# A change to a kernel

A Trainium2 kernel in raw Bass. Each change is traced through the code before it is run; then its result is given, and at the end why.

## The inputs

From the reference program:

~~~python
kernel_name = 'mk_adaln_attn_ffn_d1_seqx_r4_7d7228'
~~~

The reference program's inputs, by name, type and shape:

~~~text
x: float32 [4, 512, 256]
cond_512: float32 [4, 128]
L0_cond_down_project: float32 [256, 64]
L0_cond_down_gamma: float32 [128, 64]
L0_cond_down_beta: float32 [128, 64]
L0_cond_up_project: float32 [64, 256]
L0_cond_up_gamma: float32 [128, 256]
L0_cond_up_beta: float32 [128, 256]
L0_attn_Wp: float32 [256, 40]
L0_attn_bp: float32 [40]
L0_attn_Wv: float32 [256, 256]
L0_attn_Wo: float32 [256, 256]
L0_cond2_W_dec: float32 [128, 7710]
L0_cond2_b_dec: float32 [7710]
L0_cond2_V: float32 [30, 256]
L0_ffn_gate_w: float32 [8, 256]
L0_ffn_expert_w: float32 [8, 256, 256]
~~~

## The kernel

This version passes the check below.

~~~python
from contextlib import ExitStack
import concourse.bass as bass
from concourse import mybir
F32 = mybir.dt.float32
ALU = mybir.AluOpType
ACT = mybir.ActivationFunctionType
AX_X = mybir.AxisListType.X
P = 128
B, T, D = 4, 512, 256
TT = T // P
DC = D // P
HD = 64
H, DEPTH = 8, 5
DH = D // H
NF = 2 ** DEPTH
HG = 4
NG = H // HG
K = 30
KP = 32
E = 8
CW = 2 * P
U_COLS = D * K // 4
U_PIECE = U_COLS // 4
ROWS = 2 * CW
WARM = 8
PAIRS = [(g, 0, ((0, 0, 256), (1, 128, 128)), True, True, True) for g in range(NG)]
for _g in range(NG):
    PAIRS += [(_g, 1, ((0, 256, 256), (1, 256, 256)), False, True, False),
              (_g, 1, ((2, 256, 256), (3, 384, 128)), True, False, True)]
BP = len(PAIRS)
ALL = B * BP
BC = 2 * NG
def pair(p):
    return p // BP, PAIRS[p % BP]
def chunk(p):
    return sum(pair(i)[1][5] for i in range(p))
def width(p):
    return sum(n for _, _, n in pair(p)[1][2])
def masks(p):
    return sum(pair(i)[1][3] for i in range(p + 1))
def opening(p):
    return pair(p)[1][1] == 1 and pair(p)[1][4]
def adds(p):
    return sum(opening(i) for i in range(p + 1))
ALL_T, FIRST, SECOND = (0, 1, 2, 3), (0, 1), (2, 3)
def part(b, ts):
    return 1 if ts == FIRST else b + 2
def scaler(s):
    return "scalar" if s[2] == 0 and s[3] != SECOND else "vector"
def features(b, ts):
    return [("bias", b, ts), ("tanh", b, ts), ("feat", b, ts)]
PROLOGUE = [("gdn", (0,)), ("gup", 0), ("down", 0), ("gdn", (1, 2, 3)), ("up", 0, 0), ("up", 0, 1), ("gup", 1),
            ("VL", 0, 0), ("VL", 0, 1), *features(0, FIRST), ("VL", 0, 2), ("VL", 0, 3), ("bias", 0, SECOND),
            ("phi", 0, 0, FIRST), ("phi", 0, 1, FIRST), ("tanh", 0, SECOND), ("scores", 0), ("feat", 0, SECOND),
            ("down", 1)]
EARLY_BANK = {("gdn", (0,)): 0, ("gup", 0): 1, ("down", 0): 2, ("gdn", (1, 2, 3)): 3, ("up", 0, 0): 4, ("up", 0, 1): 5,
              ("gup", 1): 0, ("VL", 0, 0): 1, ("VL", 0, 1): 2, ("VL", 0, 2): 4, ("VL", 0, 3): 5,
              ("phi", 0, 0, FIRST): 1, ("phi", 0, 1, FIRST): 2}
def after_scores(b):
    n1, prv = b + 1, b - 1
    gaps = [[] for _ in range(BP)]
    if n1 < B:
        gaps[0] += [("up", n1, 0), ("up", n1, 1)]
        gaps[4] += [("phi", n1, 0, ALL_T), ("phi", n1, 1, ALL_T)]
    if b == 0:
        gaps[0] = [("phi", b, 0, SECOND), ("phi", b, 1, SECOND)] + gaps[0]
        gaps[1] += [("U", 1)]
        gaps[2] += [("VL", n1, 2), ("VL", n1, 3)]
        gaps[3] += [("U", 3)]
        gaps[5] += [("gup", 3), ("Uadd",)]
    elif n1 < B:
        gaps[0] += [("WoU",)] if b == 1 else []
        gaps[1] += [("zs", prv, ALL_T), ("zo", prv, 0), ("zo", prv, 1), ("VL", n1, 0), ("VL", n1, 1)]
        gaps[2] += [("VL", n1, 2), ("VL", n1, 3)]
    else:
        gaps[1] += [("zs", prv, ALL_T), ("zo", prv, 0), ("zo", prv, 1)]
        gaps[4] += [("zs", b, FIRST), ("zo", b, 0)]
    if prv >= 0:
        gaps[3] += [("zoT", prv, 0), ("zoT", prv, 1)]
    return gaps
def after_context(b):
    n1, n2, prv = b + 1, b + 2, b - 1
    gaps = [[] for _ in range(BP)]
    if b == 0:
        gaps[0] += [("U", 0)]
        gaps[1] += [("VL", n1, 0), ("VL", n1, 1)]
        gaps[2] += features(n1, ALL_T) + [("U", 2)]
        gaps[3] += [("Q",), ("gup", n2)]
        gaps[4] += [("G", 0), ("ubT",)]
        gaps[5] += [("G", 1), ("down", n2)]
    else:
        gaps[0] += [("zT", prv, ALL_T)]
        gaps[3] += [("out", prv, 0)]
        gaps[4] += [("out", prv, 1)]
        gaps[5] += [("out", prv, 2)]
    if b >= 1 and n1 < B:
        gaps[2] += features(n1, ALL_T)
    if prv >= 1:
        gaps[1] += [("out", prv - 1, 3)]
    if b >= 1 and n2 < B:
        gaps[5] += [("down", n2)]
    if b == B - 1:
        gaps[2] += [("zT", b, FIRST)]
        gaps[5] = [("zoT", b, 0), ("out", prv, 2), ("out", prv, 3)]
    return gaps
ORDER = list(PROLOGUE)
for _b in range(B):
    for _i, (_a, _c) in enumerate(zip(after_scores(_b), after_context(_b))):
        _p = _b * BP + _i
        if _p + 1 < ALL:
            ORDER += [("scores", _p + 1)]
        ORDER += _a + [("context", _p)]
        ORDER += _c
        if _p + 1 < ALL and opening(_p + 1):
            ORDER += [("add", _p + 1)]
ORDER += [("zT", B - 1, SECOND), ("out", B - 1, 0), ("zs", B - 1, SECOND), ("zo", B - 1, 1),
          ("out", B - 1, 1), ("zoT", B - 1, 1), ("out", B - 1, 2), ("out", B - 1, 3)]
NO_BANK = ("scores", "context", "add", "bias", "tanh", "feat", "Uadd", "zo")
EARLY = 6
WORK, _turns, _late = {}, [0] * EARLY, 0
for _n, _s in enumerate(s for s in ORDER if s[0] not in NO_BANK):
    if _s in EARLY_BANK:
        _k = EARLY_BANK[_s]
    else:
        _k, _late = 1 - _late % 2, _late + 1
    WORK[_s] = (_n, _k, _turns[_k])
    _turns[_k] += 1
EARLY_TURNS = [sum(k == i for k in EARLY_BANK.values()) for i in range(EARLY)]
def build(nc, x_tr, first, lift, vl, mix, bp, W_dec, b_dec, expert_tr, out_tr):
    with ExitStack() as ctx:
        def sb(name, shape, dt=F32):
            return ctx.enter_context(nc.sbuf_tensor(name, shape, dt))
        def ps(name, shape, dt=F32):
            return ctx.enter_context(nc.psum_tensor(name, shape, dt))
        def sem(name):
            return ctx.enter_context(nc.semaphore(name))
        first_sb = sb("first_sb", [P, KP + 2 * HD + DC * HD])
        cond_c = first_sb[:, 0:KP]
        gam_dn = first_sb[:, KP:KP + 2 * HD]
        dproj = first_sb[:, KP + 2 * HD:].rearrange("p (c h) -> p c h", c=DC)
        lift_sb = sb("lift_sb", [P, 3 * D])
        gam_up = lift_sb[:, 0:2 * D]
        uproj = lift_sb[:, 2 * D:3 * D]
        w_vl = sb("w_vl", [P, DC, D + H * DEPTH])
        mix_sb = sb("mix_sb", [P, 2 * DC * D + D + DC * P + DC * E])
        wo = mix_sb[:, 0:DC * D].rearrange("p (c n) -> p c n", c=DC)
        wo_t = mix_sb[:, DC * D:2 * DC * D].rearrange("p (c n) -> p c n", c=DC)
        v4 = mix_sb[:, 2 * DC * D:2 * DC * D + D]
        wt = mix_sb[:, 2 * DC * D + D:]
        bp_b = sb("bp_b", [P, H * DEPTH])
        wdec = sb("wdec", [P, (D + 1) * K])
        bdec = sb("bdec", [P, DC, K])
        bdec_row = sb("bdec_row", [B, K])
        ex_t = sb("ex_t", [P, E, DC, D])
        ident = sb("ident", [P, P])
        level = sb("level", [P, HG, NF])
        level_d = sb("level_d", [P, HG * NF])
        rootc = sb("rootc", [P, 1])
        ones = sb("ones", [P, DH])
        rank8 = sb("rank8", [P, TT, E])
        cond_b = sb("cond_b", [P, B, P])
        w_dn = sb("w_dn", [P, B, DC, HD])
        w_up = sb("w_up", [P, B, D])
        u_row = sb("u_row", [P, U_COLS + K])
        u_raw = sb("u_raw", [P, DC, B, K])
        u_w = sb("u_w", [P, DC, B, KP])
        ub_row = sb("ub_row", [B, TT, KP])
        ub_col = sb("ub_col", [P, B])
        wo_u = sb("wo_u", [P, DC, B * KP])
        q_bd = sb("q_bd", [P, TT, E])
        tiles = sb("tiles", [P, 2, HG, CW])
        gexp = sb("gexp", [P, 2, D])
        x_t = sb("x_t", [P, B, DC, T])
        act_t = sb("act_t", [P, T // 2])
        h_t = sb("h_t", [P, DC, T])
        v_sb = sb("v_sb", [P, 2, TT, D + H * DEPTH])
        logit = sb("logit", [P, TT, H * DEPTH])
        sign = sb("sign", [P, TT * H, DEPTH])
        feat = sb("feat", [P, TT * H, NF])
        phi_t = sb("phi_t", [P, 2, NG, T])
        prob = sb("prob", [P, 2, HG, ROWS])
        rden = sb("rden", [P, CW])
        ctx_t = sb("ctx_t", [P, 2, NG, T])
        z_t = sb("z_t", [P, P])
        z_nat = sb("z_nat", [P, TT, KP])
        smax = sb("smax", [P, TT])
        kmax = sb("kmax", [P, TT])
        hit = sb("hit", [P, TT, E])
        key = sb("key", [P, TT, E])
        pick = sb("pick", [P, TT, E])
        zo = sb("zo", [P, TT, E, KP])
        zo_t = sb("zo_t", [P, 2, T])
        u_dram = nc.dram_tensor("u_scratch", (B, D * K), F32, kind="Internal").ap()
        s_ps = ps("s_ps", [P, HG, ROWS])
        c_ps = [ps(f"c_ps{i}", [P, 2 * CW]) for i in range(2)]
        work = [ps(f"work{i}", [P, T]) for i in range(2)]
        work += [s_ps[:, h, :] for h in range(HG)]
        ld_first, ld_lift, ld_vl, ld_bp, ld_mix, ld_wdec, ld_bdec, ld_ex = [
            sem("ld_" + n) for n in ("first", "lift", "vl", "bp", "mix", "wdec", "bdec", "ex")]
        ld_x = [sem(f"ld_x{b}") for b in range(B)]
        ident_ready = sem("ident_ready")
        consts = sem("consts")
        wide_ready = sem("wide_ready")
        rootc_ready = sem("rootc_ready")
        filled = sem("filled")
        emptied = [sem(f"emptied{i}") for i in range(EARLY)]
        logit_ready = sem("logit_ready")
        sign_ready = sem("sign_ready")
        feat_ready = sem("feat_ready")
        scored = sem("scored")
        exped = sem("exped")
        masked = sem("masked")
        summed = sem("summed")
        added = sem("added")
        ctx_ready = sem("ctx_ready")
        u_stored = sem("u_stored")
        u_moved = sem("u_moved")
        u_ready = sem("u_ready")
        zo_ready = sem("zo_ready")
        chain_v = sem("chain_v")
        chain_p = sem("chain_p")
        stored = sem("stored")
        def full(eng, step):
            eng.wait_ge(filled, WORK[step][0] + 1)
        def done(eng, step):
            eng.wait_ge(emptied[WORK[step][1]], WORK[step][2] + 1)
        def bank(step):
            return work[WORK[step][1]]
        def empty(step):
            return emptied[WORK[step][1]]
        block = ctx.enter_context(nc.Block())
        @block.sync
        def _(sp):
            sp.dma_start(first_sb[:], first).then_inc(ld_first, 16)
            sp.dma_start(x_t[:, 0], x_tr[0].rearrange("(c p) t -> p c t", p=P)).then_inc(ld_x[0], 16)
            sp.dma_start(w_vl[:], vl.rearrange("p (c n) -> p c n", c=DC)).then_inc(ld_vl, 16)
            sp.dma_start(x_t[:, 1], x_tr[1].rearrange("(c p) t -> p c t", p=P)).then_inc(ld_x[1], 16)
            sp.dma_start(wdec[:], W_dec).then_inc(ld_wdec, 16)
            sp.dma_start(mix_sb[:], mix).then_inc(ld_mix, 16)
            sp.dma_start(ex_t[:], expert_tr.rearrange("e (c p) f -> p e c f", p=P)).then_inc(ld_ex, 16)
            for b in range(2, B):
                sp.dma_start(x_t[:, b], x_tr[b].rearrange("(c p) t -> p c t", p=P)).then_inc(ld_x[b], 16)
            for s in ORDER:
                if s == ("U", 3):
                    done(sp, s)
                    for j in range(4):
                        sp.dma_start(u_dram[:, U_COLS * j:U_COLS * (j + 1)], u_row[KP * j:KP * j + B, 0:U_COLS]
                                     ).then_inc(u_stored, 16)
                    sp.wait_ge(u_stored, 16 * 4)
                    for c in range(DC):
                        sp.dma_start(u_raw[:, c], u_dram[:, P * K * c:P * K * (c + 1)].rearrange(
                            "b (p k) -> p b k", k=K)).then_inc(u_moved, 16)
                elif s[0] == "out":
                    _, b, i = s
                    c, half = i % DC, slice(CW * (i // DC), CW * (i // DC + 1))
                    done(sp, s)
                    sp.dma_start(out_tr[b, P * c:P * (c + 1), half], x_t[:, b, c, half]).then_inc(stored, 16)
            sp.wait_ge(stored, 16 * TT * B)
        @block.gpsimd
        def _(pool):
            nc.gpsimd.memset(ident[:], 0.0).then_inc(chain_p, 1)
            pool.wait_ge(chain_p, 1)
            nc.gpsimd.affine_select(out=ident[:], in_=ident[:], compare_op=ALU.not_equal, fill=1.0, base=0,
                                    pattern=[[-1, P]], channel_multiplier=1).then_inc(ident_ready, 1)
            for m in range(DEPTH + 1):
                lo, hi = (0, 1) if m == 0 else (2 ** (m - 1), 2 ** m)
                c = (2.0 ** (1 - max(m, 1)) - 2.0 ** -DEPTH) / DEPTH
                nc.gpsimd.memset(level[:, :, lo:hi], c ** 0.5)
            for e in range(E):
                nc.gpsimd.memset(rank8[:, :, e:e + 1], float(E - e))
            nc.gpsimd.memset(feat[:, :, 0:1], 1.0)
            nc.gpsimd.memset(ones[:], 1.0)
            nc.gpsimd.memset(q_bd[:], 0.0)
            nc.gpsimd.memset(u_w[:], 0.0)
            nc.gpsimd.memset(ub_row[:], 0.0).then_inc(consts, 1)
            pool.dma_start(bp_b[:], bp.rearrange("(a n) -> a n", a=1).broadcast_to([P, H * DEPTH])
                           ).then_inc(ld_bp, 16)
            pool.dma_start(bdec[:], b_dec[0:D * K].rearrange("(c p k) -> p c k", p=P, k=K)).then_inc(ld_bdec, 16)
            pool.dma_start(bdec_row[:], b_dec[D * K:].rearrange("(a k) -> a k", a=1).broadcast_to([B, K])
                           ).then_inc(ld_bdec, 16)
            for s in ORDER:
                if s[0] == "scores" and pair(s[1])[1][3]:
                    p = s[1]
                    pool.wait_ge(exped, p + 1)
                    tri = prob[:, p % 2].rearrange("p h (s q) -> p h s q", s=2)[:, :, :, 0:P]
                    nc.gpsimd.affine_select(out=tri, in_=tri, compare_op=ALU.is_ge, fill=0.0, base=0,
                                            pattern=[[0, HG], [0, 2], [1, P]], channel_multiplier=-1
                                            ).then_inc(masked, 1)
                elif s[0] == "zo" and s[1] < B - 1:
                    _, b, hf = s
                    done(pool, ("zs", b, ALL_T))
                    for t in (2 * hf, 2 * hf + 1):
                        ins = nc.gpsimd.tensor_tensor(zo[:, t], z_nat[:, t:t + 1, :].broadcast_to([P, E, KP]),
                                                      pick[:, t, :].unsqueeze(2).broadcast_to([P, E, KP]), ALU.mult)
                    ins.then_inc(zo_ready, 1)
        @block.scalar
        def _(act):
            act.dma_start(lift_sb[:], lift).then_inc(ld_lift, 16)
            for s in ORDER:
                if s[0] == "scores":
                    p = s[1]
                    act.wait_ge(scored, p + 1)
                    if p >= 2:
                        act.wait_ge(summed, p - 1)
                        if opening(p - 2):
                            act.wait_ge(added, adds(p - 2))
                    nc.scalar.activation(prob[:, p % 2, :, 0:width(p)], s_ps[:, :, 0:width(p)], ACT.Exp
                                         ).then_inc(exped, 1)
                elif s[0] == "down":
                    full(act, s)
                    nc.scalar.activation(act_t[:], bank(s)[:, 0:T // 2], ACT.Relu).then_inc(empty(s), 1)
                elif s[0] == "VL":
                    _, b, t = s
                    full(act, s)
                    nc.scalar.copy(v_sb[:, b % 2, t, :], bank(s)[:, 0:D + H * DEPTH]).then_inc(empty(s), 1)
                elif s[0] == "tanh":
                    _, b, ts = s
                    act.wait_ge(logit_ready, part(b, ts))
                    if b >= 1:
                        act.wait_ge(feat_ready, part(b, ts) - 1)
                    nc.scalar.activation(sign[:, H * ts[0]:H * (ts[-1] + 1)],
                                         logit[:, ts[0]:ts[-1] + 1].rearrange("p t (h l) -> p (t h) l", l=DEPTH),
                                         ACT.Tanh, scale=0.5).then_inc(sign_ready, 1)
                elif s[0] == "phi" and scaler(s) == "scalar":
                    _, b, g, ts = s
                    tok = slice(P * ts[0], P * (ts[-1] + 1))
                    if b == 0:
                        act.wait_ge(rootc_ready, 1)
                    full(act, s)
                    nc.scalar.activation(phi_t[:, b % 2, g, tok], bank(s)[:, tok], ACT.Copy, scale=rootc[:]
                                         ).then_inc(empty(s), 1)
                elif s[0] == "zT":
                    _, b, ts = s
                    rows = slice(KP * ts[0], KP * (ts[-1] + 1))
                    if b == 0:
                        done(act, ("ubT",))
                    full(act, s)
                    nc.scalar.activation(z_t[rows, :], bank(s)[rows, 0:P], ACT.Identity, bias=ub_col[rows, b:b + 1]
                                         ).then_inc(empty(s), 1)
                elif s[0] == "zoT":
                    full(act, s)
                    nc.scalar.copy(zo_t[:, :, CW * s[2]:CW * (s[2] + 1)], bank(s)[:].rearrange("p (e t) -> p e t", e=2)
                                   ).then_inc(empty(s), 1)
        @block.vector
        def _(dve):
            links = [0]
            def link(ins):
                links[0] += 1
                ins.then_inc(chain_v, 1)
                dve.wait_ge(chain_v, links[0])
            def normalise(m):
                b, g, half = m // BC, m % NG, m % BC // NG
                if m >= 1:
                    dve.wait_ge(ctx_ready, m)
                link(nc.vector.reciprocal(rden[:], c_ps[m % 2][:, CW:2 * CW]))
                nc.vector.tensor_tensor(ctx_t[:, b % 2, g, CW * half:CW * (half + 1)], c_ps[m % 2][:, 0:CW], rden[:],
                                        ALU.mult).then_inc(ctx_ready, 1)
            dve.wait_ge(ld_first, 16)
            nc.vector.tensor_copy(cond_b[:], cond_c[:, 0:B].unsqueeze(2).broadcast_to([P, B, P])).then_inc(wide_ready, 1)
            dve.wait_ge(consts, 1)
            dve.wait_ge(ident_ready, 1)
            link(nc.vector.tensor_tensor(level_d[:], level[:].rearrange("p h f -> p (h f)"), ident[:], ALU.mult))
            nc.vector.reduce_sum(rootc[:], level_d[:], AX_X).then_inc(rootc_ready, 1)
            for s in ORDER:
                kind = s[0]
                if kind == "gdn":
                    g = bank(s)[:].rearrange("p (b n) -> p b n", b=B)
                    full(dve, s)
                    bs, n = slice(s[1][0], s[1][-1] + 1), len(s[1])
                    link(nc.vector.tensor_tensor(w_dn[:, bs], dproj[:].unsqueeze(1).broadcast_to([P, n, DC, HD]),
                                                 g[:, bs, 0:HD].unsqueeze(2).broadcast_to([P, n, DC, HD]), ALU.mult))
                    nc.vector.tensor_tensor(w_dn[:, bs], w_dn[:, bs],
                                            g[:, bs, HD:2 * HD].unsqueeze(2).broadcast_to([P, n, DC, HD]), ALU.add
                                            ).then_inc(empty(s), 1)
                elif kind == "gup":
                    b = s[1]
                    dve.wait_ge(ld_lift, 16)
                    full(dve, s)
                    link(nc.vector.tensor_tensor(w_up[:, b, :], uproj[:], bank(s)[:, 0:D], ALU.mult))
                    nc.vector.tensor_tensor(w_up[:, b, :], w_up[:, b, :], bank(s)[:, D:2 * D], ALU.add
                                            ).then_inc(empty(s), 1)
                elif kind == "up":
                    _, b, j = s
                    full(dve, s)
                    half = slice(T // 2 * j, T // 2 * (j + 1))
                    nc.vector.tensor_tensor(h_t[:, :, half], bank(s)[:].rearrange("p (c t) -> p c t", c=DC),
                                            x_t[:, b, :, half], ALU.add).then_inc(empty(s), 1)
                elif kind == "bias":
                    _, b, ts = s
                    span = slice(ts[0], ts[-1] + 1)
                    if ts == FIRST:
                        dve.wait_ge(ld_bp, 16)
                    if b >= 1:
                        dve.wait_ge(sign_ready, part(b, ts) - 1)
                    done(dve, ("VL", b, ts[-1]))
                    nc.vector.tensor_tensor(logit[:, span], v_sb[:, b % 2, span, D:],
                                            bp_b[:].unsqueeze(1).broadcast_to([P, len(ts), H * DEPTH]), ALU.add
                                            ).then_inc(logit_ready, 1)
                elif kind == "phi" and scaler(s) == "vector":
                    _, b, g, ts = s
                    tok = slice(P * ts[0], P * (ts[-1] + 1))
                    full(dve, s)
                    nc.vector.tensor_scalar(phi_t[:, b % 2, g, tok], bank(s)[:, tok], rootc[:], None, op0=ALU.mult
                                            ).then_inc(empty(s), 1)
                elif kind == "Q":
                    full(dve, s)
                    for j in range(TT):
                        ins = nc.vector.tensor_copy(q_bd[KP * j:KP * j + KP, j, :], bank(s)[KP * j:KP * j + KP, 0:E])
                    ins.then_inc(empty(s), 1)
                elif kind == "U":
                    m = s[1]
                    if m == 3:
                        dve.wait_ge(ld_bdec, 32)
                        full(dve, s)
                        nc.vector.tensor_tensor(ub_row[:, :, 0:K],
                                                bank(s)[0:B, U_PIECE:U_PIECE + K].unsqueeze(1).broadcast_to([B, TT, K]),
                                                bdec_row[:].unsqueeze(1).broadcast_to([B, TT, K]), ALU.add)
                    full(dve, s)
                    nc.vector.tensor_copy(u_row[:, U_PIECE * m:U_PIECE * (m + 1)], bank(s)[:, 0:U_PIECE]
                                          ).then_inc(empty(s), 1)
                elif kind == "ubT":
                    full(dve, s)
                    nc.vector.tensor_copy(ub_col[:], bank(s)[:, 0:B]).then_inc(empty(s), 1)
                elif kind == "Uadd":
                    dve.wait_ge(u_moved, 16 * DC)
                    for c in range(DC):
                        ins = nc.vector.tensor_tensor(u_w[:, c, :, 0:K], u_raw[:, c],
                                                      bdec[:, c:c + 1, :].broadcast_to([P, B, K]), ALU.add)
                    ins.then_inc(u_ready, 1)
                elif kind == "WoU":
                    full(dve, s)
                    nc.vector.tensor_copy(wo_u[:].rearrange("p c n -> p (c n)"), bank(s)[:, 0:DC * P]
                                          ).then_inc(empty(s), 1)
                elif kind == "G":
                    full(dve, s)
                    nc.vector.tensor_tensor(gexp[:, s[1], :], bank(s)[:, 0:D], v4[:], ALU.add
                                            ).then_inc(empty(s), 1)
                elif kind == "context":
                    p = s[1]
                    if pair(p)[1][5]:
                        dve.wait_ge(summed, p + 1)
                        normalise(chunk(p))
                elif kind == "add":
                    p = s[1]
                    both = prob[:, p % 2].rearrange("p h (s q) -> p h s q", s=2)
                    dve.wait_ge(exped, p + 1)
                    nc.vector.tensor_tensor(tiles[:, chunk(p) % 2], both[:, :, 0, :], both[:, :, 1, :], ALU.add
                                            ).then_inc(added, 1)
                elif kind == "zs":
                    _, b, ts = s
                    nt = len(ts)
                    span = slice(ts[0], ts[-1] + 1)
                    sc = bank(s)[:, P:P + nt * E].rearrange("p (t e) -> p t e", e=E)
                    full(dve, s)
                    if b >= 1:
                        dve.wait_ge(zo_ready, 2 * b)
                    nc.vector.tensor_copy(z_nat[:, span, :].rearrange("p t k -> p (t k)"), bank(s)[:, 0:KP * nt])
                    link(nc.vector.reduce_max(smax[:, span], sc, AX_X))
                    link(nc.vector.tensor_tensor(hit[:, span], sc,
                                                 smax[:, span].unsqueeze(2).broadcast_to([P, nt, E]), ALU.is_ge))
                    link(nc.vector.tensor_tensor(key[:, span], hit[:, span], rank8[:, span], ALU.mult))
                    link(nc.vector.reduce_max(kmax[:, span], key[:, span], AX_X))
                    nc.vector.tensor_tensor(pick[:, span], key[:, span],
                                            kmax[:, span].unsqueeze(2).broadcast_to([P, nt, E]),
                                            ALU.is_equal).then_inc(empty(s), 1)
                elif kind == "zo" and s[1] == B - 1:
                    _, b, hf = s
                    done(dve, ("zs", b, SECOND if hf else FIRST))
                    for t in (2 * hf, 2 * hf + 1):
                        ins = nc.vector.tensor_tensor(zo[:, t], z_nat[:, t:t + 1, :].broadcast_to([P, E, KP]),
                                                      pick[:, t, :].unsqueeze(2).broadcast_to([P, E, KP]), ALU.mult)
                    ins.then_inc(zo_ready, 1)
                elif kind == "out":
                    _, b, i = s
                    full(dve, s)
                    c, half = i % DC, slice(CW * (i // DC), CW * (i // DC + 1))
                    nc.vector.tensor_tensor(x_t[:, b, c, half], bank(s)[:, 0:CW], x_t[:, b, c, half], ALU.add
                                            ).then_inc(empty(s), 1)
                elif kind == "feat":
                    _, b, ts = s
                    rows = slice(H * ts[0], H * (ts[-1] + 1))
                    dve.wait_ge(sign_ready, part(b, ts))
                    if b >= 1:
                        full(dve, ("phi", b - 1, NG - 1, SECOND if b == 1 else ALL_T))
                    link(nc.vector.tensor_copy(feat[:, rows, 1:2], sign[:, rows, 0:1]))
                    for i in range(1, DEPTH):
                        n = 2 ** i
                        ins = nc.vector.tensor_tensor(feat[:, rows, n:2 * n], feat[:, rows, 0:n],
                                                      sign[:, rows, i:i + 1].broadcast_to([P, H * len(ts), n]),
                                                      ALU.mult)
                        if i < DEPTH - 1:
                            link(ins)
                    ins.then_inc(feat_ready, 1)
        @block.tensor
        def _(pe):
            def mm(o, w, r, start=True, stop=True):
                return nc.tensor.matmul(o, w, r, start=start, stop=stop, skip_group_check=True)
            def tiled(o, w, r, start, stop):
                for j in range(P // DH):
                    part = slice(DH * j, DH * (j + 1))
                    ins = mm(o[part], w[:, part], r, start=start, stop=stop)
                return ins
            def scores(p):
                b, (g, _, units, _, first, _) = pair(p)
                if p == 0:
                    for k in range(2, EARLY):
                        pe.wait_ge(emptied[k], EARLY_TURNS[k])
                else:
                    pe.wait_ge(exped, p)
                if p % BP < NG:
                    done(pe, ("phi", b, g, ALL_T if b else FIRST))
                elif b == 0 and first:
                    done(pe, ("phi", b, g, SECOND))
                for i, (kt, q0, n) in enumerate(units):
                    for h in range(HG):
                        rows = slice(NF * h, NF * (h + 1))
                        ins = mm(s_ps[:, h, CW * i:CW * i + n], phi_t[rows, b % 2, g, P * kt:P * (kt + 1)],
                                 phi_t[rows, b % 2, g, q0:q0 + n])
                ins.then_inc(scored, 1)
            def context(p):
                b, (g, half, units, diagonal, first, last) = pair(p)
                m = chunk(p)
                pe.wait_ge(exped, p + 1)
                if diagonal:
                    pe.wait_ge(masked, masks(p))
                if first and m >= 2:
                    pe.wait_ge(ctx_ready, m - 1)
                if p % BP == 0:
                    done(pe, ("VL", b, TT - 1))
                if half and last:
                    pe.wait_ge(added, adds(p))
                    for h in range(HG):
                        mm(c_ps[m % 2][DH * h:DH * (h + 1), CW:2 * CW], ones[:], tiles[:, m % 2, h, :],
                           start=False, stop=False)
                for i, (kt, q0, n) in enumerate(units):
                    lo = q0 % CW
                    for h in range(HG):
                        ins = mm(c_ps[m % 2][DH * h:DH * (h + 1), lo:lo + n],
                                 v_sb[:, b % 2, kt, DH * (HG * g + h):DH * (HG * g + h + 1)],
                                 prob[:, p % 2, h, CW * i:CW * i + n], start=(kt == 0), stop=(last and i == 1))
                    if half and first:
                        continue
                    for h in range(HG):
                        ins = mm(c_ps[m % 2][DH * h:DH * (h + 1), CW + lo:CW + lo + n], ones[:],
                                 prob[:, p % 2, h, CW * i:CW * i + n], start=False, stop=(last and i == 1))
                ins.then_inc(summed, 1)
            pe.wait_ge(ident_ready, 1)
            for _ in range(WARM):
                mm(c_ps[0][:, 0:P], ident[:], ident[:])
            for s in ORDER:
                kind = s[0]
                if kind == "scores":
                    scores(s[1])
                    continue
                if kind == "context":
                    if s[1] == 0:
                        pe.wait_ge(consts, 1)
                    context(s[1])
                    continue
                if kind in NO_BANK:
                    continue
                _, k, turn = WORK[s]
                o = bank(s)
                if turn:
                    pe.wait_ge(emptied[k], turn)
                if kind == "gdn":
                    pe.wait_ge(wide_ready, 1)
                    for b in s[1]:
                        ins = mm(o[:, P * b:P * (b + 1)], cond_b[:, b, :], gam_dn[:])
                elif kind == "gup":
                    if s[1] == 0:
                        pe.wait_ge(ld_lift, 16)
                    ins = mm(o[:], cond_b[:, s[1], :], gam_up[:])
                elif kind == "down":
                    b = s[1]
                    if b <= 1:
                        done(pe, ("gdn", (0,) if b == 0 else (1, 2, 3)))
                    pe.wait_ge(ld_x[b], 16)
                    for c in range(DC):
                        for j in range(4):
                            ins = mm(o[DH * j:DH * (j + 1), 0:T // 2], w_dn[:, b, c, DH * (j % 2):DH * (j % 2 + 1)],
                                     x_t[:, b, c, T // 2 * (j // 2):T // 2 * (j // 2 + 1)],
                                     start=(c == 0), stop=(c == DC - 1))
                elif kind == "up":
                    _, b, j = s
                    if j == 0:
                        done(pe, ("gup", b))
                        done(pe, ("down", b))
                    for c in range(DC):
                        ins = mm(o[:, T // 2 * c:T // 2 * (c + 1)], w_up[HD * j:HD * (j + 1), b, P * c:P * (c + 1)],
                                 act_t[HD * j:HD * (j + 1), :])
                elif kind == "VL":
                    _, b, t = s
                    if t == 0:
                        if b == 0:
                            pe.wait_ge(ld_vl, 16)
                        done(pe, ("up", b, 0))
                        done(pe, ("up", b, 1))
                    for c in range(DC):
                        ins = tiled(o[:, 0:D + H * DEPTH], h_t[:, c, P * t:P * (t + 1)], w_vl[:, c, :],
                                    start=(c == 0), stop=(c == DC - 1))
                elif kind == "phi":
                    _, b, g, ts = s
                    pe.wait_ge(feat_ready, part(b, ts))
                    for t in ts:
                        ins = nc.tensor.transpose(
                            o[:, P * t:P * (t + 1)],
                            feat[:, H * t + HG * g:H * t + HG * (g + 1), :].rearrange("p h f -> p (h f)"), ident[:])
                elif kind == "Q":
                    pe.wait_ge(ld_mix, 16)
                    for c in range(DC):
                        ins = mm(o[:, 0:E], wt[:, P * c:P * (c + 1)], wt[:, DC * P + E * c:DC * P + E * (c + 1)],
                                 start=(c == 0), stop=(c == DC - 1))
                elif kind == "U":
                    m = s[1]
                    if m == 0:
                        pe.wait_ge(ld_wdec, 16)
                    for j in range(4):
                        lo = U_COLS * j + U_PIECE * m
                        ins = mm(o[KP * j:KP * (j + 1), 0:U_PIECE], cond_c[:], wdec[:, lo:lo + U_PIECE])
                    if m == 3:
                        ins = mm(o[0:KP, U_PIECE:U_PIECE + K], cond_c[:], wdec[:, D * K:(D + 1) * K])
                elif kind == "ubT":
                    done(pe, ("U", 3))
                    ins = nc.tensor.transpose(o[:, 0:B], ub_row[:].rearrange("b j k -> b (j k)"), ident[0:B, 0:B])
                elif kind == "WoU":
                    pe.wait_ge(u_ready, 1)
                    pe.wait_ge(ld_mix, 16)
                    for c in range(DC):
                        for d in range(DC):
                            ins = tiled(o[:, P * c:P * (c + 1)], wo_t[:, d, P * c:P * (c + 1)],
                                        u_w[:, d].rearrange("p b k -> p (b k)"), start=(d == 0), stop=(d == DC - 1))
                elif kind == "G":
                    pe.wait_ge(ld_mix, 16)
                    pe.wait_ge(ld_ex, 16)
                    for hc in range(DC):
                        for j in range(4):
                            ins = mm(o[KP * j:KP * (j + 1), 0:D], wt[:, P * hc:P * hc + KP],
                                     ex_t[:, 4 * s[1] + j, hc, :], start=(hc == 0), stop=(hc == DC - 1))
                elif kind == "zT":
                    _, b, ts = s
                    if b == 0:
                        done(pe, ("ubT",))
                        done(pe, ("WoU",))
                    pe.wait_ge(ctx_ready, BC * b + (NG if ts == FIRST else BC))
                    for c in range(2 * DC):
                        for t in ts:
                            tok = slice(P * t, P * (t + 1))
                            w = u_w[:, c, b, :] if c < DC else wo_u[:, c - DC, KP * b:KP * (b + 1)]
                            r = x_t[:, b, c, tok] if c < DC else ctx_t[:, b % 2, c - DC, tok]
                            ins = mm(o[KP * t:KP * (t + 1), 0:P], w, r, start=(c == 0), stop=(c == 2 * DC - 1))
                elif kind == "zs":
                    _, b, ts = s
                    done(pe, ("zT", b, ts))
                    if b == 0:
                        done(pe, ("Q",))
                    rows = slice(KP * ts[0], KP * (ts[-1] + 1))
                    nc.tensor.transpose(o[:, 0:KP * len(ts)], z_t[rows, :], ident[rows, rows])
                    ins = mm(o[:, P:P + len(ts) * E], z_t[rows, :],
                             q_bd[rows, ts[0]:ts[-1] + 1].rearrange("p t e -> p (t e)"))
                elif kind == "zoT":
                    _, b, hf = s
                    pe.wait_ge(zo_ready, 2 * b + hf + 1)
                    for e in range(2):
                        for i in range(2):
                            ins = nc.tensor.transpose(
                                o[:, CW * e + P * i:CW * e + P * (i + 1)],
                                zo[:, 2 * hf + i, 4 * e:4 * e + 4, :].rearrange("p e k -> p (e k)"), ident[:])
                elif kind == "out":
                    _, b, i = s
                    if b == 0 and i == 0:
                        done(pe, ("G", 0))
                        done(pe, ("G", 1))
                    row, half = slice(P * (i % DC), P * (i % DC + 1)), slice(CW * (i // DC), CW * (i // DC + 1))
                    for c in range(2 * DC):
                        if c == DC:
                            done(pe, ("zoT", b, i // DC))
                        w = wo[:, c, row] if c < DC else gexp[:, c - DC, row]
                        r = ctx_t[:, b % 2, c, half] if c < DC else zo_t[:, c - DC, half]
                        ins = tiled(o[:, 0:CW], w, r, start=(c == 0), stop=(c == 2 * DC - 1))
                ins.then_inc(filled, 1)
def kernel(**inputs):
    import numpy as np
    import concourse.bacc as bacc
    from concourse.bass_utils import run_bass_kernel_spmd as run
    def halves(a):
        return np.concatenate([a[P * c:P * (c + 1)] for c in range(DC)], axis=1)
    def padded(a, rows):
        return np.concatenate([a, np.zeros((rows - a.shape[0], a.shape[1]), a.dtype)], axis=0)
    a = {n.removeprefix("L0_"): np.asarray(v) for n, v in inputs.items()}
    v4 = np.concatenate([padded(a["cond2_V"], KP)] * 4, axis=0)
    given = {
        "x_tr": a["x"].transpose(0, 2, 1),
        "first": np.concatenate([padded(a["cond_512"], KP).T, a["cond_down_gamma"], a["cond_down_beta"],
                                 halves(a["cond_down_project"])], axis=1),
        "lift": np.concatenate([a["cond_up_gamma"], a["cond_up_beta"],
                                np.concatenate([a["cond_up_project"]] * 2, axis=0)], axis=1),
        "vl": halves(np.concatenate([a["attn_Wv"], a["attn_Wp"]], axis=1)),
        "mix": np.concatenate([halves(a["attn_Wo"]), halves(a["attn_Wo"].T), v4, halves(v4.T),
                               halves(a["ffn_gate_w"].T)], axis=1),
        "bp": a["attn_bp"],
        "W_dec": a["cond2_W_dec"],
        "b_dec": a["cond2_b_dec"],
        "expert_tr": a["ffn_expert_w"].transpose(0, 2, 1),
    }
    nc = bacc.Bacc("TRN2", target_bir_lowering=False, num_devices=1)
    arrays, args = {}, []
    for name, laid in given.items():
        arrays["in_" + name] = np.ascontiguousarray(laid)
        args.append(nc.dram_tensor("in_" + name, laid.shape, mybir.dt.from_np(laid.dtype), kind="ExternalInput").ap())
    args.append(nc.dram_tensor("out_x", (B, D, T), F32, kind="ExternalOutput").ap())
    build(nc, *args)
    out = run(nc, [arrays], core_ids=[0]).results[0]["out_x"]
    return np.ascontiguousarray(out.transpose(0, 2, 1))
~~~

## The check

Each version is built for the chip and then run in the instruction-level simulator with its race detector on. The run must end, and the outputs must be finite and agree with the reference within bounds. A version can fail by a data race, a semaphore race, a deadlock, NaN or inf, wrong values, a read of memory that it has not written, or a refusal by the build. The simulator fills memory that was never written with NaN and refuses most reads of bytes that still belong to an earlier tile. The race detector takes semaphore waits and drains, with what follows from them, as order. Queue order serves between TensorE's matmuls and transposes, except in the row-tile case below; on another engine it does not order a compute instruction's write after an earlier compute instruction's read, whatever the distance. It also counts as data races, when nothing orders them, two engines on one PSUM bank and 32-partition quadrant, reads included; two matmuls from different row tiles of one tiling mode into one bank and quadrant; and two Pool instructions in which different Q7 cores both read or both write the same 16 partitions, the cores being counted from each operand's start partition. A wait on an engine's compute instruction covers its earlier compute instructions. Most reads of SBUF or PSUM bytes last written under another tensor's name are refused, padding included.

## Change 1, to the kernel above

~~~diff
--- before.py
+++ after.py
@@ -40,8 +40,10 @@
     return sum(pair(i)[1][3] for i in range(p + 1))
 def opening(p):
     return pair(p)[1][1] == 1 and pair(p)[1][4]
+def long(p):
+    return pair(p)[1][1] == 1
 def adds(p):
-    return sum(opening(i) for i in range(p + 1))
+    return sum(long(i) for i in range(p + 1))
 ALL_T, FIRST, SECOND = (0, 1, 2, 3), (0, 1), (2, 3)
 def part(b, ts):
     return 1 if ts == FIRST else b + 2
@@ -70,8 +72,8 @@
         gaps[5] += [("gup", 3), ("Uadd",)]
     elif n1 < B:
         gaps[0] += [("WoU",)] if b == 1 else []
-        gaps[1] += [("zs", prv, ALL_T), ("zo", prv, 0), ("zo", prv, 1), ("VL", n1, 0), ("VL", n1, 1)]
-        gaps[2] += [("VL", n1, 2), ("VL", n1, 3)]
+        gaps[1] += [("zs", prv, ALL_T), ("zo", prv, 0), ("zo", prv, 1), ("VL", n1, 0)]
+        gaps[2] += [("VL", n1, 2)]
     else:
         gaps[1] += [("zs", prv, ALL_T), ("zo", prv, 0), ("zo", prv, 1)]
         gaps[4] += [("zs", b, FIRST), ("zo", b, 0)]
@@ -93,10 +95,11 @@
         gaps[3] += [("out", prv, 0)]
         gaps[4] += [("out", prv, 1)]
         gaps[5] += [("out", prv, 2)]
-    if b >= 1 and n1 < B:
-        gaps[2] += features(n1, ALL_T)
     if prv >= 1:
         gaps[1] += [("out", prv - 1, 3)]
+    if b >= 1 and n1 < B:
+        gaps[1] += [("VL", n1, 1)]
+        gaps[2] += [("VL", n1, 3), *features(n1, ALL_T)]
     if b >= 1 and n2 < B:
         gaps[5] += [("down", n2)]
     if b == B - 1:
@@ -111,7 +114,7 @@
             ORDER += [("scores", _p + 1)]
         ORDER += _a + [("context", _p)]
         ORDER += _c
-        if _p + 1 < ALL and opening(_p + 1):
+        if _p + 1 < ALL and long(_p + 1):
             ORDER += [("add", _p + 1)]
 ORDER += [("zT", B - 1, SECOND), ("out", B - 1, 0), ("zs", B - 1, SECOND), ("zo", B - 1, 1),
           ("out", B - 1, 1), ("zoT", B - 1, 1), ("out", B - 1, 2), ("out", B - 1, 3)]
@@ -185,6 +188,7 @@
         z_nat = sb("z_nat", [P, TT, KP])
         smax = sb("smax", [P, TT])
         kmax = sb("kmax", [P, TT])
+        score = sb("score", [P, TT, E])
         hit = sb("hit", [P, TT, E])
         key = sb("key", [P, TT, E])
         pick = sb("pick", [P, TT, E])
@@ -216,6 +220,7 @@
         u_stored = sem("u_stored")
         u_moved = sem("u_moved")
         u_ready = sem("u_ready")
+        picked = sem("picked")
         zo_ready = sem("zo_ready")
         chain_v = sem("chain_v")
         chain_p = sem("chain_p")
@@ -288,7 +293,7 @@
                                             ).then_inc(masked, 1)
                 elif s[0] == "zo" and s[1] < B - 1:
                     _, b, hf = s
-                    done(pool, ("zs", b, ALL_T))
+                    pool.wait_ge(picked, b + 1)
                     for t in (2 * hf, 2 * hf + 1):
                         ins = nc.gpsimd.tensor_tensor(zo[:, t], z_nat[:, t:t + 1, :].broadcast_to([P, E, KP]),
                                                       pick[:, t, :].unsqueeze(2).broadcast_to([P, E, KP]), ALU.mult)
@@ -302,7 +307,7 @@
                     act.wait_ge(scored, p + 1)
                     if p >= 2:
                         act.wait_ge(summed, p - 1)
-                        if opening(p - 2):
+                        if long(p - 2):
                             act.wait_ge(added, adds(p - 2))
                     nc.scalar.activation(prob[:, p % 2, :, 0:width(p)], s_ps[:, :, 0:width(p)], ACT.Exp
                                          ).then_inc(exped, 1)
@@ -443,18 +448,25 @@
                 elif kind == "add":
                     p = s[1]
                     both = prob[:, p % 2].rearrange("p h (s q) -> p h s q", s=2)
+                    acc = tiles[:, chunk(p) % 2]
                     dve.wait_ge(exped, p + 1)
-                    nc.vector.tensor_tensor(tiles[:, chunk(p) % 2], both[:, :, 0, :], both[:, :, 1, :], ALU.add
-                                            ).then_inc(added, 1)
+                    if opening(p):
+                        nc.vector.tensor_tensor(acc, both[:, :, 0, :], both[:, :, 1, :], ALU.add).then_inc(added, 1)
+                    else:
+                        dve.wait_ge(added, adds(p) - 1)
+                        nc.vector.tensor_tensor(acc, acc, both[:, :, 0, :], ALU.add).then_inc(added, 1)
                 elif kind == "zs":
                     _, b, ts = s
                     nt = len(ts)
                     span = slice(ts[0], ts[-1] + 1)
-                    sc = bank(s)[:, P:P + nt * E].rearrange("p (t e) -> p t e", e=E)
+                    sc = score[:, span]
                     full(dve, s)
                     if b >= 1:
                         dve.wait_ge(zo_ready, 2 * b)
                     nc.vector.tensor_copy(z_nat[:, span, :].rearrange("p t k -> p (t k)"), bank(s)[:, 0:KP * nt])
+                    nc.vector.tensor_copy(sc.rearrange("p t e -> p (t e)"), bank(s)[:, P:P + nt * E]
+                                          ).then_inc(empty(s), 1)
+                    done(dve, s)
                     link(nc.vector.reduce_max(smax[:, span], sc, AX_X))
                     link(nc.vector.tensor_tensor(hit[:, span], sc,
                                                  smax[:, span].unsqueeze(2).broadcast_to([P, nt, E]), ALU.is_ge))
@@ -462,10 +474,10 @@
                     link(nc.vector.reduce_max(kmax[:, span], key[:, span], AX_X))
                     nc.vector.tensor_tensor(pick[:, span], key[:, span],
                                             kmax[:, span].unsqueeze(2).broadcast_to([P, nt, E]),
-                                            ALU.is_equal).then_inc(empty(s), 1)
+                                            ALU.is_equal).then_inc(picked, 1)
                 elif kind == "zo" and s[1] == B - 1:
                     _, b, hf = s
-                    done(dve, ("zs", b, SECOND if hf else FIRST))
+                    dve.wait_ge(picked, B + hf)
                     for t in (2 * hf, 2 * hf + 1):
                         ins = nc.vector.tensor_tensor(zo[:, t], z_nat[:, t:t + 1, :].broadcast_to([P, E, KP]),
                                                       pick[:, t, :].unsqueeze(2).broadcast_to([P, E, KP]), ALU.mult)
@@ -527,22 +539,22 @@
                     pe.wait_ge(ctx_ready, m - 1)
                 if p % BP == 0:
                     done(pe, ("VL", b, TT - 1))
-                if half and last:
-                    pe.wait_ge(added, adds(p))
-                    for h in range(HG):
-                        mm(c_ps[m % 2][DH * h:DH * (h + 1), CW:2 * CW], ones[:], tiles[:, m % 2, h, :],
-                           start=False, stop=False)
                 for i, (kt, q0, n) in enumerate(units):
                     lo = q0 % CW
                     for h in range(HG):
                         ins = mm(c_ps[m % 2][DH * h:DH * (h + 1), lo:lo + n],
                                  v_sb[:, b % 2, kt, DH * (HG * g + h):DH * (HG * g + h + 1)],
                                  prob[:, p % 2, h, CW * i:CW * i + n], start=(kt == 0), stop=(last and i == 1))
-                    if half and first:
+                    if half and (first or i == 0):
                         continue
                     for h in range(HG):
                         ins = mm(c_ps[m % 2][DH * h:DH * (h + 1), CW + lo:CW + lo + n], ones[:],
-                                 prob[:, p % 2, h, CW * i:CW * i + n], start=False, stop=(last and i == 1))
+                                 prob[:, p % 2, h, CW * i:CW * i + n], start=False, stop=(not half and i == 1))
+                if half and last:
+                    pe.wait_ge(added, adds(p))
+                    for h in range(HG):
+                        ins = mm(c_ps[m % 2][DH * h:DH * (h + 1), CW:2 * CW], ones[:], tiles[:, m % 2, h, :],
+                                 start=False, stop=True)
                 ins.then_inc(summed, 1)
             pe.wait_ge(ident_ready, 1)
             for _ in range(WARM):
~~~

### Trace

1. The hunks, in order.
 - `long(p)` is true for pair indices 2 to 5 of each batch; `adds` now counts those.
 - `after_scores`, 1≤b<3: VL(n1,1) and VL(n1,3) leave gaps 1 and 2. `after_context` gets VL(n1,1) in gap 1 and VL(n1,3) plus features in gap 2. `WORK` banks and turns are recomputed.
 - "add" is emitted for every long pair.
 - New SBUF `score` [128,4,8] (128 bytes a partition) and new semaphore `picked`.
 - Pool "zo" waits on `picked` at b+1; the vector "zo" waits at B+hf.
 - ACT Exp waits on `added` for every long p-2.
 - Vector "add": an opening pair writes `tiles` from both halves of `prob`; a closing pair adds half 0 of `prob` into `tiles`.
 - "zs" copies its scores out of PSUM, frees the bank there, and increments `picked` at the end.
 - `context`: the ones-matmul over unit 0 of a closing pair goes, and the `tiles` matmuls move to the end with stop=True.

2. Order and counts. Batch 0 holds pairs 0 to 5, with long at 2,3,4,5, so adds(2)=1, adds(3)=2, adds(4)=3, adds(5)=4, adds(8)=5 and adds(23)=16. DVE emits one increment per long pair in that order. The closing add's `dve.wait_ge(added, adds(p) - 1)` gives 1 at p=3, met by add(2), so its in-place read of `acc` sees completed data. The last pair, p=23, waits for 15, made by add(22).

3. VL moves, b=1: n1=2. VL(2,0) sits before context(7), VL(2,1) after it, VL(2,2) before context(8), and VL(2,3) after it, just ahead of features(2). Bias still waits `done(dve, ("VL", b, ts[-1]))`, and ts[-1]=3 is emitted before it in ORDER. The first reader, context(12), waits on VL(2,3). The half of `v_sb` being overwritten (b%2=0) was last read by context(5), and the VL fill that ACT waits for follows it on PE. The h_t reader VL(2,3) still precedes up(3,0), which comes after scores(13). Closed.

4. `score` and `picked`. `score` is written under its own name by the new copy, and `done(dve, s)` waits for that copy before reduce_max; being later on the same engine, it also covers the z_nat copy. The old `score` reads, reduce_max and is_ge, are both linked before the next write. `picked` is incremented by DVE alone: 1,2,3 for b=0..2, then 4 for (3,FIRST) and 5 for (3,SECOND). The waits are b+1 = 1..3 on Pool and B+hf = 4,5 on DVE. Can `pick` be overwritten while Pool reads it? `dve.wait_ge(zo_ready, 2 * b)` comes before the chain and covers both zo instructions of the earlier batch. The early bank release is safe too, since nothing after the copies touches PSUM.

5. Accumulation flags in `context`, chunk 2, bank c_ps[0]. Context(2), unit kt=0, has start=True and clears the bits of the 2 KiB bank for each quadrant; its outputs are columns 0..255. No ones-matmul runs there (`half and first`). In context(3), i=0 is skipped; i=1 (kt=3, lo=128, n=128) writes columns 384..511 with clear bits, so it overwrites. The `tiles` matmul over 256..511 then overwrites 256..383 and adds on 384..511. By the Trainium skill's PSUM page, a matmul without the first flag adds where the bit is set and overwrites where it is clear, so the sum is right. With half=0, stop is (i==1), and both ones-matmuls remain. The arithmetic is complete: units 0 and 1 of the opening pair, unit 0 of the closing one through `tiles`, unit 1 through ones.

6. What does add(3) read? `both[:, :, 0, :]` is prob[:, 1, h, 0:256], unit kt=2 with queries 256..511. Pair 3 has its diagonal flag True. Pool therefore runs, for scores 3, `pool.wait_ge(exped, p + 1)` = 4, then affine_select in place over `[:, :, :, 0:P]`, columns 0..127 of both sections, incrementing `masked` to 3. Question: does DVE wait for that write? The "add" branch has `dve.wait_ge(exped, p + 1)` = 4 and `added` ≥ 1. Neither mentions `masked`. The old add ran only for opening pairs, whose diagonal flag is False. The removed ones-matmul over unit 0 stood behind `pe.wait_ge(masked, masks(p))`, and that guard does not carry over to DVE.

7. Could another wait imply it? Between scores(3) and add(3), ORDER holds VL(1,2), VL(1,3), context(2), features(1), U 2, then add(3). DVE there waits for emptied VL(1,3) (ACT), sign_ready (ACT), `full` of phi(0,1,SECOND) and `full` of U 2 (PE). PE up to U 2 has waited only masked ≥ masks(1)=2; the wait for 3 is in context(3), which comes later. ACT never waits on `masked`. Pool's own earlier signals end with masked=2. So mask(3), a Pool write, and add(3), a DVE read, both hang from exped=4 alone. They touch the same bytes, columns 0..127 for all four heads, with nothing ordering them. The same pattern recurs at p=5, 9, 11 and so on.

8. Timing could also put unmasked exponentials in the denominator, but the missing order alone is a data race with the detector on, whichever runs first.

9. Remaining places. `tiles[chunk%2]` reuse at chunk 4+ is ordered: chunk 6 (p=8) overwrites slot 0, last read by context(3), and normalise(2) waited summed ≥ 4. Exp(5) waits summed 4 and added 2; context(3) needs added 2, which add(3) supplies from exped 4, so no cycle forms. Context(5) and scores(6) chain likewise. The DVE operands of the new add are all SBUF, starting at partition 0. `score` adds 128 bytes, too little growth to sum.

10. Weighing: build, deadlock, semaphore values and bank flags close. The one fault is that the closing add reads probabilities that Pool is masking in place, with no `masked` wait on DVE. It is met first at p=3, in batch 0, before any output, and it holds on every schedule. The forecast is a data race on `prob`.

Verdict before the run: it fails with a data race (chance of passing: 3 in 100).

### Result

The version failed with a data race.

~~~text
RaceCondition: Single-core race (core 0)
READ(prob) without proper synchronization with prior op WRITE(prob) which is Pool instruction #32, but this READ is only synchronized with Pool instructions through #31.
Prior Instruction I-136 :  PL TensorScalarAffineSelect wait:S[exped]>=4 out=[dt.float32@prob_set+2048:[[4096, 128], [256, 8], [1, 128]]] in=[R[Pool_zero], dt.float32@prob_set+2048:[[4096, 128], [256, 8], [1, 128]]] base=0 pattern=[[0, 4], [0, 2], [1, 128]] channel_multiplier=-1 compare_op=AluOpType.is_ge fill_value=nan  update:S[masked]++1
Current Instruction I-456 : DVE TensorTensor wait:S[added]>=1 out=[dt.float32@tiles_set:[[2048, 128], [1, 1024]]] in=[dt.float32@tiles_set:[[2048, 128], [1, 1024]], dt.float32@prob_set+2048:[[4096, 128], [512, 4], [1, 256]]] op=AluOpType.add  update:S[added]++1
~~~

## Trying a fix

Steps 6 and 7 found it: Pool instruction #32, I-136, released by exped>=4, writes prob at +2048, and DVE I-456, waiting for added>=1, reads it while synchronized only through #31. A repair can supply DVE's wait for masked 3; placed in the closing branch, it serves p=5, 9, 11 too.

~~~diff
--- before.py
+++ after.py
@@ -454,4 +454,5 @@
                         nc.vector.tensor_tensor(acc, both[:, :, 0, :], both[:, :, 1, :], ALU.add).then_inc(added, 1)
                     else:
+                        dve.wait_ge(masked, masks(p))
                         dve.wait_ge(added, adds(p) - 1)
                         nc.vector.tensor_tensor(acc, acc, both[:, :, 0, :], ALU.add).then_inc(added, 1)
~~~

`masks(3)` is 3, the count that Pool's select for pair 3 produces, so the read follows that write; every closing pair gets its own count. The new risk is a deadlock. Pool waits only for `exped` at p+1, which the add already needs, and for `picked`, whose DVE chain precedes the add in `ORDER`. No cycle is seen. A second fault hidden in the moved VL steps or the earlier `zs` release remains the smaller risk. Chance of passing: 93 in 100.

The patched version passed the check.

The pass confirms that the added wait orders the mask before the closing add in the simulator; the patched version was not run on a chip. This cures the fault. It gives up the overlap of that add, and of the DVE work queued behind it, with Pool's mask of the same pair, and keeps every part of the change. The forecast's "Pool waits only for `exped`" and `picked` omits `pool.wait_ge(chain_p, 1)`, which Pool's own first memset satisfies.

## Why change 1 failed

The deciding rule is in the Trainium skill's overview: engines run in parallel and are ordered only by semaphores, and unsynchronised access to the same memory is a real hazard.

Before the change, only opening pairs were added on DVE, and their diagonal flag is False. PE summed both units of the closing pair behind its own `masked` wait. A chip is exposed too: DVE could add unmasked exponentials into the softmax denominator. That was not run.

The trace in hindsight. Step 6 decided it, with the missing `masked` wait and the PE guard that does not carry over to DVE, and step 7 ruled out an implied order by listing what DVE, PE and ACT had waited for. Both hold. Step 3 is wrong to call context(12) the first reader of what VL(2,3) writes: the bias step for batch 2 reads columns `D:` of `v_sb` earlier, behind the `done` that step 3 names just before. The first reader of its value columns is context(15), behind the wait for VL(2,3) that context(12) makes, and the order holds for both.

The recount agrees: `masks(3)` = 3, `masks(1)` = 2, `adds(3)` - 1 = 1, and the closing adds fall at p = 3, 5, 9, 11, 15, 17, 21 and 23.

The patched version's pass agrees, in the simulator, with the closures in steps 3, 4, 5 and 9 for the moved VL steps, `picked`, `score`, the accumulation flags and `tiles` reuse, all of which it keeps.

To carry over. When a read of a buffer moves from one engine to another, list every wait that stood before the old reader and check that the order each one gave to that read still reaches the new reader, by a wait of its own or through other waits. Look above all for a third engine's in-place edit that starts from the same producer signal.
